# A change to a kernel

A Trainium2 kernel in raw Bass. Each change is traced through the code before it is run; then its result is given, and at the end why.

## The inputs

From the reference program:

~~~python
kernel_name = 'mk_adaln_ffn_d2_seqx_r2_8f540e'
~~~

The reference program's inputs, by name, type and shape:

~~~text
x: float32 [4, 1024, 1024]
fside_BxSxS_0: float32 [4, 1024, 1024]
cond_512: float32 [4, 256]
L0_cond_w: float32 [1024]
L0_cond_u: float32 [1024]
L0_ffn_weight: float32 [1024, 1024]
L0_ffn_scale_weight: float32 [1024]
L0_ffn_bias: float32 [1024]
L1_cond_w: float32 [1024]
L1_cond_u: float32 [1024]
L1_ffn_norm_w: float32 [1024]
L1_ffn_router_w: float32 [32, 1024]
L1_ffn_w1: float32 [32, 1024, 1024]
L1_ffn_w2: float32 [32, 512, 1024]
L1_ffn_sg: float32 [1024, 1024]
L1_ffn_su: float32 [1024, 1024]
L1_ffn_sd: float32 [1024, 1024]
~~~

## The kernel

This version passes the check below. Parts that the changes do not touch are left out, as marked.

~~~python
import concourse.bass as bass
from concourse import mybir
from contextlib import ExitStack
import numpy as np
BATCH, SEQ, CH, COND = 4, 1024, 1024, 256
EXPERTS, TOPK, INNER = 32, 4, 512
SHARED = 1024
P = 128
CB = CH // P
TOK = BATCH * SEQ
TT = TOK // P
BLOCKS = BATCH * CB
HALF = SEQ // 2
# ... lines 14 to 16 left out
FILLS_PER_UNIT = 8
UNITS_PER_HALF = BLOCKS // HALVES
STEPS = FILLS_PER_UNIT * UNITS_PER_HALF
ROUTED_TILES = TOK * TOPK // P + EXPERTS
LIST_TILES = ROUTED_TILES + 2
CAPACITY = TOK // P
COLUMNS = EXPERTS * CAPACITY
PUTS = 4
EARLY = TT - HT
GROUPS = 6
GC = CB * 2 * INNER // 4
HC = GC // 2
# ... lines 29 to 40 stand in the diff
D_AT = {step_d(o): o for o in range(CB)}
def adaln_moe(nc, x_t, side_t, cond, w_all, u_all, lin_sb, norm_w, router_t, shared_w, expert_w, out):
    f32, f32r, bf16 = mybir.dt.float32, mybir.dt.float32r, mybir.dt.bfloat16
    i32, u32 = mybir.dt.int32, mybir.dt.uint32
    ALU, ACT, AX = mybir.AluOpType, mybir.ActivationFunctionType, mybir.AxisListType
    ds = bass.ds
    ratio_dram = nc.dram_tensor("ratio_dram", (BLOCKS * P, SEQ), f32).ap()
    gated_dram = nc.dram_tensor("gated_dram", (BLOCKS * P, SEQ), f32).ap()
    rows_dram = nc.dram_tensor("rows_dram", (TOK + P, CH), f32).ap()
    slots_dram = nc.dram_tensor("slots_dram", (P * COLUMNS, 2), i32).ap()
    split_dram = nc.dram_tensor("split_dram", (STEPS * 2 * P, PIECE), i32).ap()
    ctx = ExitStack()
    with ctx:
        def sb(name, cols, dt=f32):
            return ctx.enter_context(nc.sbuf_tensor(name, [P, cols], dt))
        def sem(name):
            return ctx.enter_context(nc.semaphore(name))
        OP = CB * HALF
        with nc.sbuf_tensor("plain", [P, 6 * OP + 2 * SLOTS * PIECE], f32) as plain:
            plain = plain[:, :]
        halves = sb("halves", 6 * OP + 2 * SLOTS * PIECE, f32r)
# ... lines 62 to 68 left out
        split_part = lambda m, part: split_w[m].rearrange("p (j w c) -> p w j c", j=2, w=2)[:, part]
        C1 = [plain[:, 2 * OP + o * HALF:2 * OP + (o + 1) * HALF] for o in range(CB)]
        ZROWS = plain[:, 0:OP].rearrange("p (t c) -> p t c", t=HT)
        EW = GROUPS * GC
        whi, wlo = ([halves[:, (2 * q + part) * GC:(2 * q + part + 1) * GC] for q in range(GROUPS)] for part in range(2))
        xhi, xlo = halves[:, 2 * EW:2 * EW + 1024], halves[:, 2 * EW + 1024:2 * EW + 2048]
        ahi, alo = halves[:, 2 * EW + 2048:2 * EW + 2560], halves[:, 2 * EW + 2560:2 * EW + 3072]
        SCAN = 8 * SEQ
        part0 = SCAN + OP
        work = sb("work", part0 + 11 * HALF)
        K, X, EK, EKV, W, F, G, N = (work[:, i * SEQ:(i + 1) * SEQ] for i in range(8))
        side_of, x_of = (K, X), (X, K)
# ... lines 81 to 87 stand in the diff
        act = work[:, EW + 2048:EW + 2560]
        slots = work[:, part0 + 7 * HALF:part0 + 11 * HALF].bitcast(i32)
        cols = R[:, 0:LIST_TILES].bitcast(i32)
        no_slots = plain[:, 0:2 * COLUMNS].bitcast(i32)
        RESET, LG, CAND, INCL, SPARE = K, X, EK, F, G
        HOT = [b.bitcast(bf16)[:, i * SEQ:(i + 1) * SEQ] for b in (EKV, W) for i in range(2)]
        chosen = N[:, 0:512].bitcast(bf16)
# ... lines 95 to 99 left out
        acc = sb("acc", TT * EXPERTS)
# ... lines 101 to 105 left out
        decay = sb("decay", 2 * BLOCKS)
        uu = sb("uu", 2 * BLOCKS)
        open_part, past, edge, cap, low = (sb(name, 2 * BLOCKS) for name in ("open_part", "past", "edge", "cap", "low"))
        edge_in = sb("edge_in", 2)
        ww = sb("ww", 2 * CB)
        lsb = sb("lsb", 2 * CB)
        nrm = sb("nrm", CB)
        rw = sb("rw", CB * EXPERTS)
        ident = sb("ident", P)
        ones = sb("ones", P)
        before = sb("before", P, bf16)
        allb = sb("allb", P, bf16)
        tf = sb("tf", BATCH)
        half_tf = sb("half_tf", BATCH)
        neg_gain = sb("neg_gain", BLOCKS)
        cuts = sb("cuts", EXPERTS, i32)
        row_idx = sb("row_idx", 1, i32)
# ... lines 123 to 128 stand in the diff
        ps_cnt = ps[3]
        ps_h, ps_xt, ps_y = ps[0], ps[3], ps[2]
        ps_at = [ps[1][:, 0:256], ps[1][:, 512:768]]
        s = {}
        for name in (
            "k_in x_in ramp consts_in cond_in kc ek ekv euk h_fwd h_edge h_bwd h_all den g_ln g_inv nf n_edge nb "
            "wv_done num newton1 newton2 sig_steps sig_x gated gated_raw ratio ratio_out gated_out "
            "split_hi split_lo split_pe chunk product read_out c_hi c_lo sig1_steps sig1 c1 z sq z_hi z_lo res "
            "z_tr logits sums z_copy z_out mean r_ln r_exp newton_r r_set l_copy l_tr l_acc silu_steps silu_sig "
            "a_hi_s a_lo_s o_tr o_copy o_out prep prep_act masks rt rt_act rt_mask rt_pe cnt_copy "
# ... lines 139 to 141 left out
        ).split():
            s[name] = sem(name)
        ONE_AHEAD = (
            "o_tr o_copy o_out gated w_lo num ratio ratio_out gated_out a_tr w1_read w2_read act_done x_lo y_lo y_hi"
        ).split()
        piece_sem = [[sem(f"piece_in{i}_{j}") for j in range(2)] for i in range(SLOTS)]
        raw_sem = [sem(f"raw_in{m}") for m in range(4)]
# ... lines 149 to 155 stand in the diff
            eng.sem_inc(s["apart"], 1)
        def wait(eng, name, value):
            if not (isinstance(value, int) and value <= 0):
                eng.wait_ge(s[name], value)
        def arrived(h, k):
            return (h * (STEPS // SLOTS) + (k // SLOTS + 1)) * 16
        def cl_arrived(h, c):
# ... lines 163 to 165 left out
        def before_all(h):
            return isinstance(h, int) and h < 0
        def final(h, which=HALVES - 1):
            return isinstance(h, int) and h == which
        def number(step, first):
            return L_AT[step] if first and step < 2 * CB else step - CB
        def products(h, first):
            return [(i, number(i, first)) for i in range(STEPS) if not (first and i in D_AT)]
        def x_added(h, o, first):
            return h * STEPS + (number(step_l(o), first) + 1)
        def summed(h, o):
            return (h + 1) * STEPS + ((o if final(h) else step_d(o)) - CB + 1)
        def scaled_gate(h, j):
            return h * STEPS + (CB + 2 * j + 1)
# ... lines 180 to 185 left out
        staged = lambda q, part: stage[:, q * GC + part.start:q * GC + part.stop]
        def expert_loop(eng, opening, head, tile, close):
# ... lines 188 to 194 left out
            with eng.Fori(1, EXPERTS) as e:
                first = eng.value_load(cuts[0:1, ds(e - 1, 1)], min_val=0, max_val=ROUTED_TILES - 2) + 2
                end = eng.value_load(cuts[0:1, ds(e, 1)], min_val=1, max_val=ROUTED_TILES - 2) + 2
                head(first, e)
                with eng.If(first + 1 < end):
                    with eng.Fori(first + 1, end) as g:
                        tile(g, e)
            close(eng.value_load(cuts[0:1, EXPERTS - 1:EXPERTS], min_val=1, max_val=ROUTED_TILES - 2) + 1)
        def with_halves(eng, unit, fill, tail, alone, weights=lambda: None):
# ... lines 204 to 208 left out
            def last_alone(i):
                fill(-1, STEPS - FILLS_PER_UNIT + i, first=False, prev=False, next_=True)
# ... lines 211 to 214 left out
            for q in range(UNITS_PER_HALF):
                unit(2 * UNITS_PER_HALF + q, q % 2, lambda i: fill(0, q * FILLS_PER_UNIT + i, first=True, prev=False, next_=True))
            with eng.Fori(1, HALVES - 2) as h:
                for q in range(UNITS_PER_HALF):
                    unit(h * UNITS_PER_HALF + (2 * UNITS_PER_HALF + q), q % 2,
                         lambda i: fill(h, q * FILLS_PER_UNIT + i, first=False, prev=True, next_=True))
            for h in range(HALVES - 2, HALVES):
                for i in range(STEPS):
                    fill(h, i, first=False, prev=True, next_=h < HALVES - 1)
            tail()
        @block.sync
        def _(sp):
            for name in ONE_AHEAD:
                sp.sem_inc(s[name], 1)
            for done in split_sem:
                sp.sem_inc(done, 1)
            sp.sem_inc(s["split_pe"], 4)
            sp.sem_inc(s["split_lo"], 2)
            sp.dma_start(ww[:, :], w_all).then_inc(s["cond_in"], 16)
            sp.dma_start(work[:, 0:BATCH * COND], cond.to_broadcast([P, BATCH * COND])).then_inc(s["cond_in"], 16)
            for dst, src in ((uu, u_all), (lsb, lin_sb), (nrm, norm_w), (rw, router_t)):
                sp.dma_start(dst[:, :], src).then_inc(s["consts_in"], 16)
            def load_piece(h, k, step):
                for j in range(2):
                    wait(sp, "chunk" if j == 0 else "product", h * STEPS + (k - SLOTS + 1))
                    sp.dma_start(piece[k % SLOTS][j].bitcast(i32), split_dram[(2 * step + j) * P:(2 * step + j + 1) * P, :])\
                        .then_inc(piece_sem[k % SLOTS][j], 16)
            first_half = [(k, i) for i, k in products(0, True)]
            def next_piece(h, k, first, next_):
                ahead = k + AHEAD
                if ahead < STEPS - CB:
                    load_piece(h, ahead, dict(first_half)[ahead] if first else ahead + CB)
                else:
                    load_piece(h, ahead, ahead - (STEPS - CB) if next_ else step_d(ahead - (STEPS - CB)))
            def load_cl(h, c):
                rows, cols = half_rows(h, c)
                if c < 2:
                    wait(sp, "c1", (h - 1) * CB + (CB - 2 + c + 1))
                else:
                    wait(sp, "c_lo", h * CB + (c - 1))
                sp.wait_ge(s["gated_out"], ((h // 2) * CB + (c + 1)) * 16 + 1)
                sp.dma_start(RL[c % 2], gated_dram[rows, cols]).then_inc(rl_sem[c % 2], 16)
            def load_rl(h, o):
                rows, cols = half_rows(h, o)
                if o < 2:
                    sp.wait_ge(s["c_lo"], h * CB + (CB - 2 + o + 1))
                else:
                    sp.wait_ge(s["c1"], h * CB + (o - 1))
                if o == 0:
                    sp.wait_ge(s["ratio_out"], (h // 2 + 1) * CB * 16 + 1)
# ... lines 265 to 282 stand in the diff
                if final(h, HALVES - 2) and i == 2:
# ... lines 284 to 290 stand in the diff
                sp.dma_start(rows_dram[ds(h * HALF, HALF), :].rearrange("(t p) c -> p t c", p=P), ZROWS).then_inc(s["z_out"], 16)
            def store_zeros():
                sp.wait_ge(s["zero_set"], 1)
                sp.dma_start(rows_dram[TOK:TOK + P, :], SPARE).then_inc(s["zero_out"], 16)
            def store_out(h, o):
                sp.wait_ge(s["o_copy"], h * CB + (o + 2))
                to = out[ds(h * HALF, HALF), o * P:(o + 1) * P].rearrange("(t p) c -> p t c", p=P)
                sp.dma_start(to, RS.rearrange("p (t c) -> p t c", c=P)).then_inc(s["o_out"], 16)
# ... lines 299 to 301 left out
            def load_group(j, q):
                sp.dma_start(stage[:, q * GC:(q + 1) * GC], expert_w[(j * GROUPS + q) * P:(j * GROUPS + q + 1) * P, :])\
                    .then_inc(w_in[q], 16)
            def tail():
                sp.wait_ge(s["cols_set"], 1)
                for o in range(CB):
                    if o + AHEAD < CB:
                        load_piece(HALVES, o + AHEAD - CB, step_d(o + AHEAD))
# ... lines 310 to 313 left out
                sp.wait_ge(s["read_out"], HALVES * STEPS)
# ... lines 315 to 317 left out
            def load_raw(u, m):
                sp.wait_ge(s["split_pe"], u * 4 + (m + 1))
                sp.dma_start(raw_w[m], shared_w[ds((u * 4 + m) * P, P), :]).then_inc(raw_sem[m], 16)
# ... lines 321 to 329 left out
            def weights():
                for m in range(4):
                    sp.wait_ge(split_sem[m], 8 * 16 + 1)
                for k, i in first_half[:AHEAD]:
                    load_piece(0, k, i)
            sp.wait_ge(s["prep"], 1)
            sp.dma_start(K, side_t[0:P, :]).then_inc(s["k_in"], 16)
            sp.wait_ge(s["gated"], 1)
            sp.dma_start(X, x_t[0:P, :]).then_inc(s["x_in"], 16)
            for m in range(4):
                load_raw(0, m)
            with_halves(sp, unit, fill, tail, alone, weights)
            def load_weights(j):
                for q in range(GROUPS):
                    sp.wait_ge(s["w_lo"], (j - 1) * PIECES + (2 * q + 3 if q < 4 else q + 6))
                    sp.dma_start(stage[:, q * GC:(q + 1) * GC],
                                 expert_w[ds((j * GROUPS + q) * P, P), :]).then_inc(w_in[q], 16)
            load_weights(1)
            with sp.Fori(2, EXPERTS) as j:
                load_weights(j)
        @block.gpsimd
        def _(pool):
            pool.memset(ident[:, :], 0.0).then_inc(s["masks"], 1)
# ... lines 353 to 365 stand in the diff
            pool.memset(no_slots, 0).then_inc(s["fill_set"], 1)
            pool.wait_ge(s["fill_set"], 1)
            pool.iota(no_slots.rearrange("p (c w) -> p c w", w=2)[:, :, 0], pattern=[[0, COLUMNS]],
                      base=TOK, channel_multiplier=1).then_inc(s["fill_set"], 1)
            pool.wait_ge(s["fill_set"], 2)
            pool.dma_start(slots_dram.rearrange("(p c) w -> p (c w)", p=P), no_slots).then_inc(s["fill_out"], 16)
            def gather_rows(g):
                at = pool.value_load(cols[0:1, ds(g, 1)], min_val=0, max_val=COLUMNS - 1)
# ... lines 374 to 380 left out
            def add_rows(g):
# ... lines 382 to 387 left out
                pool.indirect_dma_start(out[:, :], bass.IndirectOffsetOnAxis(add_idx[:, :].bitcast(u32), 0),
                                        y, None, compute_op=ALU.add).then_inc(s["y_out"], 16)
# ... lines 390 to 398 left out
            def clip(u, par):
                pool.wait_ge(s["k_in"], (u + 1) * 16)
                wait(pool, "h_fwd", u * 2)
                wait(pool, "ekv", u)
# ... lines 403 to 424 left out
            pool.wait_ge(s["res"], HALVES * CB)
# ... lines 426 to 445 left out
        def _(sc):
# ... lines 447 to 451 left out
            sc.activation(ww[:, :], ww[:, :], ACT.Exp, scale=-1.0).then_inc(s["prep_act"], 1)
            def sigmoid(place, src, steps, n, out_sem, bias=0.0):
                sc.activation(place, src, ACT.Exp, scale=-1.0, bias=bias).then_inc(s[steps], 1)
                sc.wait_ge(s[steps], n * 2 + 1)
                sc.activation(place, place, ACT.Ln, bias=ones[:, 0:1]).then_inc(s[steps], 1)
                sc.wait_ge(s[steps], n * 2 + 2)
                sc.activation(place, place, ACT.Exp, scale=-1.0).then_inc(s[out_sem], 1)
# ... lines 459 to 464 left out
            def load_x(u, par):
                sc.wait_ge(s["wv_done"], 2 * u)
                sc.dma_start(x_of[par], x_t[ds(u % BLOCKS * P, P), :]).then_inc(s["x_in"], 16)
            def unit(u, par, fill):
                fill(0)
                def edges(l):
# ... lines 471 to 473 left out
                    sc.activation(edge_in[:, 0:1], F[:, SEQ - 1:SEQ], ACT.Copy, scale=edge[:, at]).then_inc(s["h_edge"], 1)
                    sc.wait_ge(s["nf"], u * 2 + l + 1)
                    apart(sc)
                    sc.activation(edge_in[:, 1:2], G[:, SEQ - 1:SEQ], ACT.Copy, scale=edge[:, at]).then_inc(s["n_edge"], 1)
                def euk(l):
# ... lines 479 to 483 left out
                    sc.activation(W, side_of[par], ACT.Exp, bias=uu[:, ds(u + l * BLOCKS, 1)]).then_inc(s["euk"], 1)
                def inverse(l):
# ... lines 486 to 490 left out
                    sc.activation(N, F, ACT.Ln).then_inc(s["g_ln"], 1)
# ... lines 492 to 494 left out
                    sc.activation(N, N, ACT.Exp, scale=-1.0).then_inc(s["g_inv"], 1)
# ... lines 496 to 498 left out
                sigmoid(x_of[par], x_of[par], "sig_steps", u, "sig_x")
# ... lines 500 to 534 left out
            def silu(h, j):
                k = CB + 2 * j
                sc.wait_ge(s["product"], h * STEPS + (k + 1))
                wait(sc, "read_out", h * STEPS + k)
                sigmoid(SG, bank(k % 4), "silu_steps", h * CB + j, "silu_sig")
            def act_hi(h, j):
                sc.wait_ge(s["read_out"], scaled_gate(h, j) + 1)
                if j == 0:
                    wait(sc, "product", h * STEPS + CB)
# ... lines 544 to 547 left out
                sc.activation(RS, OUT_BANK, ACT.Copy).then_inc(s["o_copy"], 1)
            def rows_copy(h, o):
                sc.wait_ge(s["z_tr"], h * CB + (o + 1))
                sc.activation(ZROWS[:, :, o * P:(o + 1) * P], Z_BANK.rearrange("p (t c) -> p t c", t=HT), ACT.Copy)\
                    .then_inc(s["z_copy"], 1)
            def fill(h, i, first, prev, next_):
                if prev and i == 0:
# ... lines 555 to 561 stand in the diff
                            wait(sc, "sums", h * CB + o)
                            sc.activation(SQ, C1[o], ACT.Square).then_inc(s["sq"], 1)
                    for o in range(CB):
# ... lines 565 to 579 stand in the diff
                        rows_copy(h, CB - 1)
                        sc.wait_ge(s["logits"], (h + 1) * CB)
                        sc.wait_ge(s["z_lo"], h * CB + (CB - 1))
                        sc.activation(Z0[0:EXPERTS, :], LOGIT_BANK[0:EXPERTS, :], ACT.Copy).then_inc(s["l_copy"], 1)
                    for j in range(CB):
                        if i == step_g(j) + 1:
                            silu(h, j)
                    for j in range(CB - 1):
                        if i == step_g(j) + 2:
# ... lines 589 to 595 stand in the diff
                            if c == 0 and before_all(h):
                                sc.wait_ge(s["fill_out"], 16)
                            sc.activation(chi[:, c * HALF:(c + 1) * HALF], RL[c % 2], ACT.Copy).then_inc(s["c_hi"], 1)
                if final(h, HALVES - 2) and i == 2 * CB + 6:
                    weigh_choices(0, EARLY, 1)
                if final(h) and i == 2 * CB + 5:
                    weigh_choices(EARLY, TT, 3)
# ... lines 603 to 606 left out
            def tail():
                act_hi(HALVES - 1, CB - 1)
                sc.wait_ge(s["z_out"], 16 * HALVES)
                for o in range(CB):
                    if o == 4:
                        sc.wait_ge(s["product"], HALVES * STEPS - CB)
# ... lines 613 to 618 left out
                sc.wait_ge(s["product"], HALVES * STEPS)
                for q in range(4, GROUPS):
                    split_part_hi(0, q, parts(q)[0])
            def split_x(g, after=True):
                if after:
                    sc.wait_ge(s["w1_read"], (g - 1) * 4 + 5)
                sc.wait_ge(s["x_tr"], g + 1)
                sc.activation(xhi, ps_xt[:, :], ACT.Copy).then_inc(s["x_hi"], 1)
            def split_part_hi(j, q, part):
# ... lines 628 to 634 stand in the diff
            sc.wait_ge(s["prep"], PREP + 3)
            sc.activation(past[:, :], open_part[:, :], ACT.Ln).then_inc(s["prep_act"], 1)
            sc.wait_ge(s["prep"], PREP + 8)
            side_exp(0)
            with_halves(sc, unit, fill, tail, alone)
            def split_weights(j, q, g):
                sc.wait_ge(s["w1_read"] if q < 4 else s["w2_read"],
                           (g - 1) * 4 + (q + 2) if q < 4 else (g - 1) * 2 + (q - 2))
                for part in parts(q):
                    split_part_hi(j, q, part)
# ... lines 645 to 651 left out
            def weigh(g):
# ... lines 653 to 655 left out
                sc.activation(y[:, 0:512], ps_y[:, 0:512], ACT.Copy, scale=gain_of(g)).then_inc(s["y_hi"], 1)
# ... lines 657 to 681 left out
        def _(ve):
# ... lines 683 to 686 left out
            ve.tensor_scalar(half_tf[:, :], tf[:, :], 0.5, 0.5, ALU.mult, ALU.add).then_inc(s["prep"], 1)
            for b in range(BATCH):
                ve.tensor_scalar(neg_gain[:, b * CB:(b + 1) * CB], tf[:, b:b + 1].to_broadcast([P, CB]), -0.2, -0.8,
                                 ALU.mult, ALU.add).then_inc(s["prep"], 1)
# ... lines 691 to 697 left out
            ve.tensor_scalar(open_part[:, :], decay[:, :], -1.0, 1.0, ALU.mult, ALU.add).then_inc(s["prep"], 1)
            ve.wait_ge(s["prep"], PREP + 1)
            ve.scalar_tensor_tensor(open_part[:, :], decay[:, :], 1.0, open_part[:, :], ALU.add, ALU.mult).then_inc(s["prep"], 1)
# ... lines 701 to 712 left out
            def unit(u, par, fill):
# ... lines 714 to 717 left out
                for l in range(2):
# ... lines 719 to 721 left out
                    ve.tensor_tensor_scan(F, d, EK, 0.0, ALU.mult, ALU.add).then_inc(s["h_fwd"], 1)
                    if l == 0:
                        ve.wait_ge(s["ekv"], u + 1)
                    ve.tensor_tensor_scan(G, d, EKV, 0.0, ALU.mult, ALU.add).then_inc(s["nf"], 1)
                    ve.wait_ge(s["h_fwd"], n + 1)
                    ve.wait_ge(s["h_edge"], n + 1)
                    ve.tensor_tensor_scan(F[:, ::-1], d, F[:, ::-1], edge_in[:, 0:1], ALU.mult, ALU.add).then_inc(s["h_bwd"], 1)
# ... lines 729 to 731 left out
                    ve.scalar_tensor_tensor(F, W, cap[:, at], F, ALU.min, ALU.add).then_inc(s["h_all"], 1)
# ... lines 733 to 737 left out
                    ve.tensor_tensor_scan(G[:, ::-1], d, G[:, ::-1], edge_in[:, 1:2], ALU.mult, ALU.add).then_inc(s["nb"], 1)
# ... lines 739 to 741 left out
                    ve.tensor_tensor(G, G, W, ALU.add).then_inc(s["num"], 1)
# ... lines 743 to 769 left out
            def rank(t0, t1, choices):
                n, at = t1 - t0, tiles_of(t0, t1)
                logits, cand = LG[:, at], CAND[:, at]
                by_t = lambda a: a.rearrange("p (t o) -> p t o", o=1).to_broadcast([P, n, EXPERTS])
                if choices[0] == 0:
                    done(ve.tensor_copy(te(logits), acc3[:, t0:t1, :]))
                for k in choices:
                    top, mark, hot = tops[:, k * TT + t0:k * TT + t1], marks[:, k * TT + t0:k * TT + t1], HOT[k][:, at]
                    done(ve.reduce_max(top, te(logits), axis=AX.X))
                    done(ve.tensor_tensor(te(cand), te(logits), by_t(top), ALU.is_equal))
# ... lines 780 to 782 left out
                    done(ve.scalar_tensor_tensor(logits, hot, -1e30, logits, ALU.mult, ALU.add))
            def rank_start():
# ... lines 785 to 787 left out
                done(ve.tensor_scalar(rev, rampf, -1.0, float(EXPERTS), ALU.mult, ALU.add))
# ... lines 789 to 792 left out
            def rank_end(t0, t1):
# ... lines 794 to 798 left out
                done(ve.tensor_tensor(chosen[:, at], HOT[0][:, at], HOT[1][:, at], ALU.add))
                done(ve.tensor_tensor(chosen[:, at], chosen[:, at], HOT[2][:, at], ALU.add))
                ve.tensor_tensor(chosen[:, at], chosen[:, at], HOT[3][:, at], ALU.add).then_inc(s["rt_mask"], 1)
# ... lines 802 to 810 left out
            def count_before(t0, t1, phase):
# ... lines 812 to 817 left out
                done(ve.tensor_tensor_scan(INCL[:, at], RESET[:, at], LG[:, at], 0.0, ALU.mult, ALU.add))
# ... lines 819 to 822 left out
                else:
                    done(ve.tensor_tensor(needed, base, totals, ALU.add))
            def place_start(t0, t1, phase):
                n, at = t1 - t0, tiles_of(t0, t1)
                ve.wait_ge(s["rt_pe"], 2 * phase + 2)
                done(ve.tensor_tensor(te(CAND[:, at]), te(ps_cnt[:, 0:n * EXPERTS]),
                                      LG[:, at].rearrange("p (e t) -> p t e", t=n), ALU.add))
                if phase:
                    done(ve.tensor_tensor(te(CAND[:, at]), te(CAND[:, at]), per_e(base, n), ALU.add))
# ... lines 832 to 835 left out
            def place_end(t0, t1):
# ... lines 837 to 839 left out
                done(ve.tensor_scalar(column, choice, 1.0 / P, -(P - 1) / (2.0 * P), ALU.mult, ALU.add))
                done(ve.tensor_scalar(column, column, 12582912.0, None, ALU.add))
                done(ve.tensor_scalar(column, column, -12582912.0, None, ALU.add))
                done(ve.tensor_scalar(choice, choice, float(COLUMNS), float(COLUMNS), ALU.mult, ALU.add))
                done(ve.scalar_tensor_tensor(choice, column, 1.0 - P * COLUMNS, choice, ALU.mult, ALU.add))
                done(ve.scalar_tensor_tensor(choice, marks3[:, :, t0:t1], -float(CAPACITY), choice, ALU.mult, ALU.add))
                ve.tensor_copy(where.rearrange("p (t k) -> p t k", k=TOPK)[:, t0:t1, :],
                               choice.rearrange("p k t -> p t k")).then_inc(s["entry_ready"], 1)
            def set_bounds():
# ... lines 849 to 856 left out
                done(ve.tensor_tensor_scan(ends, rampf, small, 0.0, ALU.mult, ALU.add))
                done(ve.tensor_tensor(opens, ends, small, ALU.subtract))
                done(ve.tensor_scalar(ends, ends, -2.0, None, ALU.add))
# ... lines 860 to 867 left out
            def list_pair():
                done(ve.tensor_scalar(pair[:, P + 1:P + EXPERTS], small[:, 0:EXPERTS - 1], -1.0, float(CAPACITY), ALU.mult, ALU.add))
# ... lines 870 to 875 left out
            def list_end():
                ve.wait_ge(s["rt_pe"], 6)
                done(ve.tensor_tensor(rampg, ps_cnt[:, 512:512 + LIST_TILES], rampg, ALU.add))
                done(ve.tensor_scalar(rampg, rampg, float(COLUMNS - 1), None, ALU.min))
                ve.tensor_copy(cols, rampg).then_inc(s["cols_set"], 1)
# ... lines 881 to 930 left out
            def await_product(h, k):
                ve.wait_ge(s["product"], h * STEPS + (k + 1))
            def gated_up(h, j):
# ... lines 934 to 937 left out
                ve.tensor_tensor(T, bank(k % 4), SG, ALU.mult).then_inc(s["read_out"], 1)
                ve.wait_ge(s["read_out"], scaled_gate(h, j))
                await_product(h, k + 1)
                wait(ve, "a_lo_s", h * CB + j)
                if j == 0:
                    ve.wait_ge(s["o_tr"], h * CB + 1)
                ve.tensor_tensor(OV, bank((k + 1) % 4), T, ALU.mult).then_inc(s["read_out"], 1)
            def split_act_lo(h, j):
                ve.wait_ge(s["a_hi_s"], h * CB + (j + 1))
                part = slice(j * HALF, (j + 1) * HALF)
                ve.tensor_tensor(alo_s[:, part], OV, ahi_s[:, part].bitcast(f32), ALU.subtract).then_inc(s["a_lo_s"], 1)
            def split_z_lo(h, o):
                ve.wait_ge(s["z_hi"], h * CB + (o + 1))
                part = slice(o * HALF, (o + 1) * HALF)
                ve.tensor_tensor(zlo[:, part], Z[o % 2], zhi[:, part].bitcast(f32), ALU.subtract).then_inc(s["z_lo"], 1)
            def split_c_lo(h, c):
                ve.wait_ge(s["c_hi"], h * CB + (c + 1))
                part = slice(c * HALF, (c + 1) * HALF)
                ve.tensor_tensor(clo[:, part], RL[c % 2], chi[:, part].bitcast(f32), ALU.subtract).then_inc(s["c_lo"], 1)
            def down(h, o, k, hk):
                await_product(hk, k)
                if o == 0:
                    ve.wait_ge(s["a_lo_s"], (h + 1) * CB)
# ... lines 961 to 967 stand in the diff
                ve.wait_ge(s["mean"], h + 1)
                steps = h * 2
                ve.scalar_tensor_tensor(SG, R, -0.5, R, ALU.mult, ALU.mult).then_inc(s["newton_r"], 1)
                ve.wait_ge(s["newton_r"], steps + 1)
                ve.tensor_tensor(SG, SG, SQ, ALU.mult).then_inc(s["newton_r"], 1)
# ... lines 973 to 994 stand in the diff
                            ve.wait_ge(rl_sem[o % 2], rl_arrived(h, o))
                            ve.tensor_tensor(C1[o], SG, RL[o % 2], ALU.mult).then_inc(s["c1"], 1)
                        if prev and i == step_d(o) + 1:
                            down(h - 1, o, number(step_d(o), False), h)
# ... lines 999 to 1006 stand in the diff
                        if i == step_d(o) + 1:
# ... lines 1008 to 1017 stand in the diff
                                       Z_BANK.rearrange("p (t e) -> p t e", t=HT)[:, :, 0:EXPERTS]).then_inc(s["l_acc"], 1)
                    for j in range(CB - 1):
                        if i == step_g(j) + 2:
                            gated_up(h, j)
                        if i == step_g(j) + 3:
# ... lines 1023 to 1029 stand in the diff
                    ve.wait_ge(s["ek"], BLOCKS + 1)
                    ve.wait_ge(s["x_in"], 16 * (BLOCKS + 1))
                if final(h, HALVES - 2):
                    route_early(i)
                if final(h):
                    route_last(i)
            def tail():
# ... lines 1037 to 1042 left out
                    down(HALVES - 1, o, o - CB, HALVES)
                for q in range(4, GROUPS):
                    split_part_lo(0, q, 0)
            def split_part_lo(j, q, i):
                part = parts(q)[i]
                ve.wait_ge(s["w_hi"], j * PIECES + (2 * q + i + 1 if q < 4 else q + 5))
                ve.tensor_tensor(wlo[q][:, part], staged(q, part), whi[q][:, part].bitcast(f32), ALU.subtract).then_inc(s["w_lo"], 1)
# ... lines 1050 to 1056 stand in the diff
                    split_part_lo(j, q, i)
            def gate_up(g, a):
                ve.wait_ge(s["silu_done"], g * 2 + a + 1)
                part = act[:, a * 256:a * 256 + 256]
                ve.tensor_tensor(part, ps_h[:, a * 512 + 256:a * 512 + 512], part, ALU.mult).then_inc(s["act_done"], 1)
            def split_act(g, a):
                ve.wait_ge(s["a_hi"], g * 2 + a + 1)
# ... lines 1064 to 1085 left out
                split_weights(j, 4)
                split_weights(j, 5)
            def close(g):
                weigh(g - 1)
                split_act(g, 0)
                split_act(g, 1)
                weigh(g)
# ... lines 1093 to 1099 stand in the diff
                    pe.wait_ge(s["split_hi"], u * 4 + (m + 1))
                    pe.wait_ge(s["split_lo"], u * 4 + (m + 1))
                    for j in range(2):
                        part = slice(j * HALF, (j + 1) * HALF)
                        pe.matmul(ps[m % 2][:, part], ident[:, :], raw_w[m][:, part], start=True, stop=False)
                        last = pe.matmul(ps[m % 2][:, part], neg_ident,
                                         split_w[m][:, 2 * j * HALF:(2 * j + 1) * HALF].bitcast(f32), start=False, stop=True)
                    last.then_inc(s["split_pe"], 1)
            pe.wait_ge(s["split_lo"], 2 * UNITS_PER_HALF * 4 + 2)
            def product(h, k, hi, lo, ready, at):
                wait(pe, "read_out", h * STEPS + (k - 3))
                for j in range(2):
                    pe.wait_ge(piece_sem[k % SLOTS][j], arrived(h, k))
                    chunk = piece[k % SLOTS][j]
                    for c in range(CB // 2 * j, CB // 2 * (j + 1)):
                        if ready:
                            pe.wait_ge(s[ready], at + (c + 1))
                        part = slice(c * HALF, (c + 1) * HALF)
                        col = c % (CB // 2) * P
                        w_hi, w_lo = chunk[:, col:col + P], chunk[:, HALF + col:HALF + col + P]
                        for w, op in ((w_hi, hi), (w_hi, lo), (w_lo, hi)):
                            last = pe.matmul(bank(k % 4), w, op[:, part],
                                             start=(c == 0 and w is w_hi and op is hi), stop=(c == CB - 1 and w is w_lo))
                    last.then_inc(s["chunk" if j == 0 else "product"], 1)
            def square_sums(h, o):
                pe.wait_ge(s["sq"], h * CB + (o + 1))
                if o == 0:
                    wait(pe, "mean", h)
                    if final(h):
                        pe.wait_ge(s["entry_ready"], 1)
                pe.matmul(SUM_BANK, ones[:, :], SQ, start=(o == 0), stop=(o == CB - 1)).then_inc(s["sums"], 1)
            def by_token(h, o):
                pe.wait_ge(s["z"], h * CB + (o + 1))
                wait(pe, "z_copy", h * CB + o)
                if o == 0:
                    wait(pe, "l_acc", h)
                    wait(pe, "l_copy", h)
                for t in range(HT):
                    last = pe.transpose(Z_BANK[:, t * P:(t + 1) * P], Z[o % 2][:, t * P:(t + 1) * P], ident[:, :])
                last.then_inc(s["z_tr"], 1)
                pe.matmul(LOGIT_BANK[0:EXPERTS, :], rw[:, o * EXPERTS:(o + 1) * EXPERTS], Z[o % 2], start=(o == 0), stop=(o == CB - 1))\
                    .then_inc(s["logits"], 1)
            def logits_by_token(h):
                pe.wait_ge(s["l_copy"], h + 1)
                pe.wait_ge(s["z_copy"], h * CB + CB)
                for t in range(HT):
                    last = pe.transpose(Z_BANK[:, t * P:(t + 1) * P], Z0[:, t * P:(t + 1) * P], ident[:, :])
                last.then_inc(s["l_tr"], 1)
# ... lines 1148 to 1153 left out
            def count_chosen(t0, t1, phase, before_each):
                if before_each:
                    pe.wait_ge(s["cnt_copy"], phase + 1)
                else:
# ... lines 1158 to 1161 left out
                    pe.wait_ge(s["mean"], HALVES - 1 + phase)
# ... lines 1163 to 1182 left out
            def half(h, first):
                ks = dict(products(h, first))
                for i in range(STEPS):
                    if i in ks:
                        if i >= 2 * CB:
                            product(h, ks[i], zhi, zlo, "z_lo" if i == 2 * CB else None, h * CB)
                        elif i in L_AT:
                            product(h, ks[i], chi, clo, "c_lo" if i == 0 else None, h * CB)
# ... lines 1191 to 1199 stand in the diff
                            by_token(h, o)
                    if i == 2 * CB:
                        logits_by_token(h)
                    if final(h, HALVES - 2):
                        if i == 2 * CB + 6:
                            count_chosen(0, EARLY, 0, False)
                        if i == 2 * CB + 9:
# ... lines 1207 to 1228 left out
            def transpose_act(g, a):
                pe.wait_ge(s["act_done"], g * 2 + a + 2)
                wait(pe, "a_lo", (g - 1) * 2 + a + 1)
# ... lines 1232 to 1286 left out
            pe.wait_ge(s["read_out"], HALVES * STEPS)
            pe.wait_ge(s["o_copy"], HALVES * CB + 1)
            expert_loop(pe, opening, head, tile, close)
def kernel(x, fside_BxSxS_0, cond_512, L0_cond_w, L0_cond_u, L0_ffn_weight, L0_ffn_scale_weight, L0_ffn_bias,
# ... lines 1291 to 1295 left out
    by_partition = lambda v: a(v).reshape(CB, P).T
    blocks = lambda v: np.ascontiguousarray(a(v).transpose(0, 2, 1)).reshape(BLOCKS * P, SEQ)
    w1 = a(L1_ffn_w1).reshape(-1, 2, 4, P, 2, 2, 256).transpose(0, 5, 1, 3, 2, 4, 6).reshape(-1, 4, P, GC)
    w2 = a(L1_ffn_w2).reshape(-1, 2, 2, P, CH).transpose(0, 1, 3, 2, 4).reshape(-1, 2, P, GC)
    pieces = lambda v: v.reshape(CB, P, CB, P).transpose(2, 1, 0, 3).reshape(CB, P, PIECE)
    lin, gate, up, down = pieces(a(L0_ffn_weight).T), pieces(a(L1_ffn_sg)), pieces(a(L1_ffn_su)), pieces(a(L1_ffn_sd))
    steps = {}
    for o in range(CB):
        steps[step_l(o)], steps[step_d(o)], steps[step_g(o)], steps[step_g(o) + 1] = lin[o], down[o], gate[o], up[o]
    shared_w = np.stack([steps[i] for i in range(STEPS)]).reshape(STEPS * P, PIECE)
    expert_w = np.concatenate([w1, w2], 1).reshape(-1, GC)
    arrays = {
        "x_t": blocks(x),
# ... lines 1309 to 1321 left out
    out = nc.dram_tensor("out", (TOK + P, CH), mybir.dt.float32, kind="ExternalOutput").ap()
    adaln_moe(nc, *ins, out)
    r = run_bass_kernel_spmd(nc, [arrays], core_ids=[0])
    return r.results[0]["out"][:TOK].reshape(BATCH, SEQ, CH)
~~~

## The check

Each version is built for the chip and then run in the instruction-level simulator with its race detector on. The run must end, and the outputs must be finite and agree with the reference within bounds. A version can fail by a data race, a semaphore race, a deadlock, NaN or inf, wrong values, a read of memory that it has not written, or a refusal by the build. The simulator fills memory that was never written with NaN and refuses most reads of bytes that still belong to an earlier tile.

## Change 1, to the kernel above

~~~diff
--- before.py
+++ after.py
@@ -29,12 +29,32 @@
 PIECES = 10
 SLOTS = 4
 AHEAD = SLOTS - 1
+STEP_L = (0, 1, 2, 4, 6, 8, 10, 11)
+STEP_D = (3, 5, 7, 9, 12, 13, 14, 15)
+TURN_AT = (5, 7, 9, 11, 13, 14, 15, 17)
+COPY_AT = (6, 8, 10, 12, 14, 15, 17, 18)
+SQUARE_AT = (3, 4, 5, 7, 9, 11, 13, 13)
+SUM_AT = (5, 5, 6, 8, 10, 12, 13, 14)
+R_AT = 2 * CB - 1
 def step_l(o):
-    return 0 if o == 0 else 2 * o - 1
+    return STEP_L[o]
+def step_d(o):
+    return STEP_D[o]
 def square_step(o):
-    return step_l(o) + 3 if o < CB - 1 else 2 * CB - 1
-def step_d(o):
-    return 2 * o + 2 if o < CB - 1 else 2 * CB - 1
+    return SQUARE_AT[o]
+def sum_step(o):
+    return SUM_AT[o]
+def turn_step(o):
+    return TURN_AT[o]
+def copy_step(o):
+    return COPY_AT[o]
+def store_step(o):
+    return COPY_AT[o] + 1
+C_LOAD = (22, 22, 23, 24, 25, 26, 27, 29)
+C_HIGH = (23, 24, 25, 26, 27, 28, 29, 30)
+C_LOW = (24, 25, 26, 27, 28, 29, 30, 31)
+C_LOAD_ALONE = (24, 24, 25, 26, 27, 28, 29, 30)
+C_ALONE = (24, 25, 26, 27, 28, 29, 30, 31)
 def step_g(j):
     return 2 * CB + 2 * j
 L_AT = {step_l(o): o for o in range(CB)}
@@ -81,7 +101,7 @@
         RES = work[:, SCAN:part0]
         neg_ident = RES[:, 0:P]
         Z0, Z1, SQ, RS, OV, R, SG, XL0, XL1, RL0, RL1 = (work[:, part0 + i * HALF:part0 + (i + 1) * HALF] for i in range(11))
-        XL, RL, Z, T = [XL0, XL1], [RL0, RL1], [Z0, Z1], SQ
+        XL, RL, Z, T = [Z0, Z1, XL0, XL1], [RL0, RL1], [Z0, Z1], SQ
         stage = work[:, 0:EW]
         hx = work[:, EW:EW + 1024]
         y = work[:, EW + 1024:EW + 2048]
@@ -123,6 +143,7 @@
         add_idx = sb("add_idx", 1, i32)
         ramp = sb("ramp", EXPERTS, i32)
         lsb_neg = sb("lsb_neg", CB)
+        eps = sb("eps", 1)
         ps = [ctx.enter_context(nc.psum_tensor(f"ps{i}", [P, 1024], f32)) for i in range(4)]
         bank = lambda i: ps[i // 2][:, (i % 2) * 512:(i % 2) * 512 + 512]
         Z_BANK, OUT_BANK, SUM_BANK, LOGIT_BANK = (bank(i) for i in range(4, 8))
@@ -149,7 +170,7 @@
         split_sem = [sem(f"split_out{m}") for m in range(4)]
         rl_sem = [sem(f"rl_in{i}") for i in range(2)]
         put_sem = [sem(f"put_out{i}") for i in range(PUTS)]
-        xl_sem = [sem(f"xl_in{i}") for i in range(2)]
+        xl_sem = [sem(f"xl_in{i}") for i in range(4)]
         w_in = [sem(f"w_in{q}") for q in range(GROUPS)]
         block = ctx.enter_context(nc.Block())
         def apart(eng):
@@ -265,18 +286,20 @@
                 sp.dma_start(RL[o % 2], ratio_dram[rows, cols]).then_inc(rl_sem[o % 2], 16)
             def load_xl(h, o):
                 rows, cols = half_rows(h, o)
-                wait(sp, "res", h * CB + (o - 1))
-                sp.dma_start(XL[o % 2], x_t[rows, cols]).then_inc(xl_sem[o % 2], 16)
+                if o < 2:
+                    wait(sp, "l_tr", h)
+                wait(sp, "res", h * CB + (o - 3))
+                sp.dma_start(XL[o % 4], x_t[rows, cols]).then_inc(xl_sem[o % 4], 16)
             def fill(h, i, first, prev, next_):
                 if not before_all(h) and any(i == a for a, _ in products(h, first)):
                     next_piece(h, number(i, first), first, next_)
                 if not before_all(h):
                     for o in range(CB):
-                        if i == step_l(o):
+                        if i == (step_d(o - 4) + 1 if o >= 4 else o // 2):
                             load_xl(h, o)
-                        if i == step_l(o):
+                        if i == (step_l(o - 2) + 2 if o >= 2 else o):
                             load_rl(h, o)
-                        if prev and i == step_d(o) + 4:
+                        if prev and i == store_step(o):
                             store_out(h - 1, o)
                     if i == 2 * CB + 2:
                         store_rows(h)
@@ -284,7 +307,7 @@
                     store_zeros()
                 if next_:
                     for c in range(CB):
-                        if i == STEPS - CB + max(c - 1, 0):
+                        if i == (C_LOAD_ALONE if before_all(h) else C_LOAD)[c]:
                             load_cl(h + 1, c)
             def store_rows(h):
                 sp.wait_ge(s["z_copy"], h * CB + CB)
@@ -353,13 +376,14 @@
             pool.memset(allb[:, :], 1.0).then_inc(s["masks"], 1)
             pool.memset(before[:, :], 1.0).then_inc(s["masks"], 1)
             pool.memset(ones[:, :], 1.0).then_inc(s["masks"], 1)
-            pool.wait_ge(s["masks"], 4)
+            pool.memset(eps[:, :], 1e-6).then_inc(s["masks"], 1)
+            pool.wait_ge(s["masks"], 5)
             pool.affine_select(out=ident[:, :], in_=ident[:, :], compare_op=ALU.not_equal, fill=1.0,
                                base=0, pattern=[[-1, P]], channel_multiplier=1).then_inc(s["masks"], 1)
             pool.affine_select(out=before[:, :], in_=before[:, :], compare_op=ALU.is_gt, fill=0.0,
                                base=0, pattern=[[1, P]], channel_multiplier=-1).then_inc(s["masks"], 1)
             pool.memset(neg_ident, 0.0).then_inc(s["masks"], 1)
-            pool.wait_ge(s["masks"], 7)
+            pool.wait_ge(s["masks"], 8)
             pool.affine_select(out=neg_ident, in_=neg_ident, compare_op=ALU.not_equal, fill=-1.0,
                                base=0, pattern=[[-1, P]], channel_multiplier=1).then_inc(s["masks"], 1)
             pool.iota(ramp[:, :], pattern=[[1, EXPERTS]], base=0, channel_multiplier=0).then_inc(s["ramp"], 1)
@@ -555,7 +579,7 @@
                     act_hi(h - 1, CB - 1)
                 if not before_all(h):
                     for o in range(CB):
-                        if prev and i == step_d(o) + 3:
+                        if prev and i == copy_step(o):
                             out_copy(h - 1, o)
                         if i == square_step(o):
                             sc.wait_ge(s["c1"], h * CB + (o + 1))
@@ -565,15 +589,16 @@
                         if i == step_l(o) + 1:
                             sc.wait_ge(s["read_out"], x_added(h, o, first))
                             wait(sc, "c1", h * CB + o)
-                            sigmoid(SG, XL[o % 2], "sig1_steps", h * CB + o, "sig1", bias=lsb_neg[:, o:o + 1])
-                    if i == 2 * CB:
-                        sc.wait_ge(s["mean"], h + 1)
-                        sc.activation(R, SQ, ACT.Ln).then_inc(s["r_ln"], 1)
+                            sigmoid(SG, XL[o % 4], "sig1_steps", h * CB + o, "sig1", bias=lsb_neg[:, o:o + 1])
+                    if i == R_AT:
+                        sc.wait_ge(s["sums"], h * CB + CB)
+                        sc.activation(R, SUM_BANK, ACT.Ln, bias=eps[:, :], scale=1.0 / CH).then_inc(s["r_ln"], 1)
                         sc.wait_ge(s["r_ln"], h + 1)
                         sc.activation(R, R, ACT.Exp, scale=-0.5).then_inc(s["r_exp"], 1)
+                    if i == 2 * CB:
                         for o in range(CB):
                             sc.wait_ge(s["z"], h * CB + (o + 1))
-                            sc.wait_ge(s["res"], h * CB + CB)
+                            sc.wait_ge(s["res"], h * CB + (o + 1))
                             sc.activation(zhi[:, o * HALF:(o + 1) * HALF], Z[o % 2], ACT.Copy).then_inc(s["z_hi"], 1)
                             if o:
                                 rows_copy(h, o - 1)
@@ -589,7 +614,7 @@
                             act_hi(h, j)
                 if next_:
                     for c in range(CB):
-                        if i == STEPS - CB + c:
+                        if i == (C_ALONE if before_all(h) else C_HIGH)[c]:
                             sc.wait_ge(rl_sem[c % 2], cl_arrived(h + 1, c))
                             if c == 0 and not before_all(h):
                                 sc.wait_ge(s["z_out"], (h + 1) * 16)
@@ -628,7 +653,7 @@
                 sc.wait_ge(w_in[q], (j + 1) * 16)
                 sc.activation(whi[q][:, part], staged(q, part), ACT.Copy).then_inc(s["w_hi"], 1)
             sc.wait_ge(s["consts_in"], 64)
-            sc.wait_ge(s["masks"], 4)
+            sc.wait_ge(s["masks"], 5)
             sc.activation(lsb_neg[:, :], lsb[:, CB:2 * CB], ACT.Copy, scale=-1.0).then_inc(s["prep_act"], 1)
             sc.wait_ge(s["prep_act"], 4)
             sc.preload_act_table_set("natural_log_exp_and_others")
@@ -961,7 +986,7 @@
                 ve.wait_ge(s["o_tr"], h * CB + (o + 1))
                 ve.wait_ge(s["res"], h * CB + (o + 1))
                 ve.tensor_tensor(OV, bank(k % 4), RES[:, o * HALF:(o + 1) * HALF], ALU.add).then_inc(s["read_out"], 1)
-            def normalize(h):
+            def root(h):
                 ve.wait_ge(s["sums"], h * CB + CB)
                 ve.tensor_scalar(SQ, SUM_BANK, 1.0 / CH, 1e-6, ALU.mult, ALU.add).then_inc(s["mean"], 1)
                 ve.wait_ge(s["r_exp"], h + 1)
@@ -973,22 +998,25 @@
                 ve.wait_ge(s["newton_r"], steps + 2)
                 ve.scalar_tensor_tensor(R, SG, 1.5, R, ALU.add, ALU.mult).then_inc(s["r_set"], 1)
                 ve.wait_ge(s["r_set"], h + 1)
-                for o in range(CB):
-                    if o < 2:
-                        wait(ve, "l_tr", h)
-                    else:
-                        ve.wait_ge(s["z_lo"], h * CB + (o - 1))
-                        ve.wait_ge(s["logits"], h * CB + (o - 1))
-                    ve.scalar_tensor_tensor(Z[o % 2], C1[o], nrm[:, o:o + 1], R, ALU.mult, ALU.mult).then_inc(s["z"], 1)
-                    if o:
-                        split_z_lo(h, o - 1)
-                split_z_lo(h, CB - 1)
+            def normalize(h, o):
+                if o < 2:
+                    wait(ve, "l_tr", h)
+                else:
+                    ve.wait_ge(s["z_lo"], h * CB + (o - 1))
+                    ve.wait_ge(s["logits"], h * CB + (o - 1))
+                ve.scalar_tensor_tensor(Z[o % 2], C1[o], nrm[:, o:o + 1], R, ALU.mult, ALU.mult).then_inc(s["z"], 1)
+                if o:
+                    split_z_lo(h, o - 1)
             def fill(h, i, first, prev, next_):
                 if prev and i == 0:
                     gated_up(h - 1, CB - 1)
                 if prev and i == 1:
                     split_act_lo(h - 1, CB - 1)
                 if not before_all(h):
+                    if i == 2 * CB:
+                        root(h)
+                        normalize(h, 0)
+                        normalize(h, 1)
                     for o in range(CB):
                         if i == step_l(o) + 2:
                             ve.wait_ge(s["sig1"], h * CB + (o + 1))
@@ -999,8 +1027,8 @@
                         if i == step_l(o) + 1:
                             k = number(step_l(o), first)
                             await_product(h, k)
-                            ve.wait_ge(xl_sem[o % 2], (h * (CB // 2) + (o // 2 + 1)) * 16)
-                            ve.scalar_tensor_tensor(XL[o % 2], bank(k % 4), lsb[:, o:o + 1], XL[o % 2], ALU.mult, ALU.add)\
+                            ve.wait_ge(xl_sem[o % 4], (h * (CB // 4) + (o // 4 + 1)) * 16)
+                            ve.scalar_tensor_tensor(XL[o % 4], bank(k % 4), lsb[:, o:o + 1], XL[o % 4], ALU.mult, ALU.add)\
                                 .then_inc(s["read_out"], 1)
                     for o in range(CB):
                         part = slice(o * HALF, (o + 1) * HALF)
@@ -1008,10 +1036,12 @@
                             if prev:
                                 ve.wait_ge(s["read_out"], summed(h - 1, o))
                             ve.wait_ge(s["c1"], h * CB + (o + 1))
-                            ve.scalar_tensor_tensor(RES[:, part], XL[o % 2], lsb[:, CB + o:CB + o + 1], C1[o],
+                            ve.scalar_tensor_tensor(RES[:, part], XL[o % 4], lsb[:, CB + o:CB + o + 1], C1[o],
                                                     ALU.add, ALU.add).then_inc(s["res"], 1)
                     if i == 2 * CB:
-                        normalize(h)
+                        for o in range(2, CB):
+                            normalize(h, o)
+                        split_z_lo(h, CB - 1)
                     if i == 2 * CB + 2:
                         ve.wait_ge(s["l_tr"], h + 1)
                         ve.tensor_copy(acc[:, ds(h * (HT * EXPERTS), HT * EXPERTS)].rearrange("p (t e) -> p t e", t=HT),
@@ -1023,7 +1053,7 @@
                             split_act_lo(h, j)
                 if next_:
                     for c in range(CB):
-                        if i == STEPS - CB + c:
+                        if i == (C_ALONE if before_all(h) else C_LOW)[c]:
                             split_c_lo(h + 1, c)
                 if final(h, HALVES - 2) and i == 0:
                     ve.memset(SPARE, 0.0).then_inc(s["zero_set"], 1)
@@ -1050,7 +1080,7 @@
             def split_x(g):
                 ve.wait_ge(s["x_hi"], g + 1)
                 ve.tensor_tensor(xlo, ps_xt[:, :], xhi.bitcast(f32), ALU.subtract).then_inc(s["x_lo"], 1)
-            ve.wait_ge(s["masks"], 8)
+            ve.wait_ge(s["masks"], 9)
             with_halves(ve, unit, fill, tail, lambda u, i: None)
             def split_weights(j, q):
                 for i in range(len(parts(q))):
@@ -1093,7 +1123,7 @@
             expert_loop(ve, opening, head, tile, close)
         @block.tensor
         def _(pe):
-            pe.wait_ge(s["masks"], 8)
+            pe.wait_ge(s["masks"], 9)
             pe.wait_ge(s["consts_in"], 64)
             with pe.Fori(0, 2 * UNITS_PER_HALF) as u:
                 for m in range(4):
@@ -1191,9 +1221,9 @@
                         else:
                             product(h, ks[i], ahi_s, alo_s, "a_lo_s" if D_AT[i] == 0 else None, (h - 1) * CB)
                     for o in range(CB):
-                        if i == square_step(o):
+                        if i == sum_step(o):
                             square_sums(h, o)
-                        if not first and i == step_d(o) + (2 if o < CB - 2 else 1):
+                        if not first and i == turn_step(o):
                             out_by_token(h - 1, o)
                     if i == 2 * CB - 1:
                         for o in range(CB):
~~~

### Trace

1. The hunks in order:
 - Schedule tables replace the formulas for `step_l`, `step_d`, `square_step`. New tables cover sums, turns, copies, stores, C loads and C splits, plus `R_AT` = 15.
 - `XL` becomes four buffers `[Z0, Z1, XL0, XL1]`. `eps` is a new [P,1] tensor, and `xl_sem` grows to four.
 - SP: `load_xl` waits `l_tr` and `res` at `o - 3`. Load and store steps move.
 - Pool: one more `masks` increment, with waits 5, 8 and 9.
 - ScalarE: `R` is now computed from `SUM_BANK` with `eps`, at step 15. `z_hi` waits `res` per block.
 - VectorE: `normalize` is split into `root` plus per-block calls, and `XL` indices are mod 4.
 - PE: `sum_step` and `turn_step`.

2. Constants: HALVES = 8, CB = 8, UNITS_PER_HALF = 4, STEPS = 32. L steps 0,1,2,4,6,8,10,11 and D steps 3,5,7,9,12,13,14,15 cover 0..15 once each. `shared_w` is packed through the same functions, so weights match their steps. `read_out` is incremented at product step + 1 for both kinds, one per step, so its count keeps product order. `summed` and `x_added` both use `number`, so they follow.

3. `masks`: the memsets of ident, allb, before, ones and eps give 5. Two selects and the `neg_ident` memset give 8, and the last select gives 9. ScalarE waits 5, VectorE and PE wait 9. `eps` is written before `masks` 5, so its read is covered. It costs 4 bytes per partition before padding.

4. `XL` recycling. Block 4 goes into Z0: `wait(sp, "res", h * CB + 1)` means `res(0)` has read Z0. Blocks 5, 6, 7 wait 2, 3, 4, likewise correct. At half h, block 0 waits 8h-3 (block 4 of the previous half), block 2 waits 8h-1, block 3 waits 8h. `xl_sem[o % 4]` is awaited at (2h + o//4 + 1)*16, two loads per half on each, and the second load follows a consumer that waited for the first.

5. Can block 1's load into Z1 overwrite Z1 before `split_z_lo(h-1, 7)` reads it? `l_tr` follows `l_copy`, which waits only 7 of the 8 `z_lo`. But SP, in steps 17..31 of the earlier half, waits in `load_piece` for products past k = 8. PE's product at step 16 waits `z_lo` up to h*CB + 8. That chain closes it. Z1's other readers, `z_hi(7)` and `by_token(7)`, precede `l_tr`.

6. Does `normalize(h, 0)` overwrite an x still needed? Z0 held block 4, whose `res` is at VectorE step 13; Z1 held block 5, step 14. `root` and `normalize` run at 16. `res(7)` comes after them, but reads XL[3] = XL1. The sigmoid reads are covered because `c1` waits `sig1`. No overwrite.

7. Deadlock trace in a non-first half. SP step 4: `load_xl(4)` waits `res(0)`, at VectorE step 4, after `down(0)` on the step 3 product, loaded earlier by SP. ScalarE square(1) at step 4 waits `sums` 1, issued by PE at step 5. PE there needs only earlier reads and square(0), and turn(0) needs `down(0)` at VectorE step 4. sum(1) then finds square(1).
 Middle: squares 6 and 7 at ScalarE 13 wait PE sum(6), which follows turn(4), which waits `down(4)` at VectorE 13, issued before `c1(7)`. It progresses.
 Last: turn(6) at 15, then `down(7)` at VectorE 16, turn(7) at PE 17, copy(7) at 18, store(7) at 19. `gated_up(h, 0)` at 18 waits `o_tr` 8h+1, which is turn(7). It closes.

8. C loads: load c (c >= 2) at SP step 21+c waits `c_lo(c-2)` at VectorE step 22+c, whose last product piece was issued by SP step 18+c. No cycle. For half 1, c = 7 now waits at step 29 for `gated_out` of unit 15, formerly at step 30. The store's place in the ScalarE unit is left out (lines 500 to 534), so this rests undecided. The alone tables keep the old steps.

9. `z_hi(o)` now waits `res` o+1, not 8. The alias of `zhi` is left out. The passing code already let `z_hi(o)` run before later `normalize` calls read later C1 blocks, so only C1[o] can be at stake, and its two readers are exactly `z(o)` and `res(o)`.

10. `SUM_BANK` = bank(6). Formerly VectorE read it in `ve.tensor_scalar(SQ, SUM_BANK, ...)`, raised `mean`, and ScalarE waited `mean` and read SQ. Now ScalarE does `sc.wait_ge(s["sums"], h * CB + CB)` and `sc.activation(R, SUM_BANK, ACT.Ln, ...)`. VectorE's `root` still does `ve.wait_ge(s["sums"], h * CB + CB)` and reads the same bank. Is there any order between the two reads? VectorE waits `r_exp` only after issuing its read. ScalarE no longer waits `mean` before its own read. With h = 0, both are released by `sums` = 8. The preceding VectorE work, `res(5)` and `res(6)`, does not need that value, nor does ScalarE have other work at step 15, so both can be parked on one semaphore and start together.
 Both read all 128 partitions and all 512 columns. The Trainium skill's PSUM page says two different engines on one bank and quadrant at once raise `PSUM_COLLISION`, ScalarE read against VectorE read included, with colliding readers mostly getting wrong data. The removed `mean` wait was what kept them apart. This suspicion stays open as a fault.

11. Other uses of that bank: sum(0) of the next half waits `mean` and a square that ScalarE issues after its Ln, so that write is ordered. The counting matmuls come after step 16's products, which depend on `z_lo`, hence on `r_exp`. SQ is written by `mean` after PE's last sum. The Newton step still waits `mean` and `r_exp`. R's former readers were awaited through `z`.

12. Weighing: buffer recycling and the traced step order hold. The bank meeting of step 10 occurs in every half, with no semaphore between the reads. Two reads alone do not alter data in a plain byte-level race, which leaves some chance that the check tolerates them. By the hardware rule it is a PSUM bank conflict, first met in half 0 at step 15/16. The unseen `gated_out` placement ranks below it. The forecast is a bank conflict on `SUM_BANK`.

Verdict before the run: it fails with a data race (chance of passing: 42 in 100).

### Result

The version failed with a data race.

~~~text
PsumBankConflict: PSUM bank conflict (core 0): DVE READ(ps3) and the earlier Activation READ(ps3) both use PSUM bank 6, partitions 0-31, and nothing orders them: the earlier instruction is Activation instruction #322 and engine DVE is only synchronized with Activation instructions through #321.
Prior Instruction I-2964 : ACT Activation wait:S[sums]>=8 out=[dt.float32@work_set+14848:[[17920, 128], [1, 512]]] in=[dt.float32@ps3_set:[[1024, 128], [1, 512]], dt.float32@eps_set:[[1, 128], [1, 1]], 0.0009765625, 0] func=ActivationFunctionType.Ln  update:S[r_ln]++1
Current Instruction I-5342 : DVE TensorScalarPtr wait:S[sums]>=8 out=[dt.float32@work_set+13312:[[17920, 128], [1, 512]]] in=[dt.float32@ps3_set:[[1024, 128], [1, 512]], 0.0009765625, 0.000001] op0=AluOpType.mult reverse0=False op1=AluOpType.add reverse1=False apply_transpose=False is_tensor_scalar_addr=False is_scalar_tensor_tensor=False is_tensor_tensor_scan=False negate_second_output=False  update:S[mean]++1
~~~

## Trying a fix

Step 10 found it. ACT I-2964 (#322), raising `r_ln`, and DVE I-5342, raising `mean`, both wait only `sums` 8 before reading `ps3` bank 6. DVE knows ACT through #321. Making `root` wait `r_ln` orders the reads and keeps ScalarE's early direct read.

~~~diff
--- before.py
+++ after.py
@@ -989,4 +989,5 @@
             def root(h):
                 ve.wait_ge(s["sums"], h * CB + CB)
+                ve.wait_ge(s["r_ln"], h + 1)
                 ve.tensor_scalar(SQ, SUM_BANK, 1.0 / CH, 1e-6, ALU.mult, ALU.add).then_inc(s["mean"], 1)
                 ve.wait_ge(s["r_exp"], h + 1)
~~~

`r_ln` rises once per half, so h + 1 names this half's Ln. That Ln, at step 15, needs nothing from `root`, so no cycle arises. The next `r_ln` increment follows new `sums`, which follow `mean` and so this wait. PE's reuse of bank 6 through `mean` now follows both reads. The first stop may have hidden the undecided earlier C load of step 8 or a fault in later halves, which is the main risk. Chance of passing: 77 in 100.

The patched version passed the check.

The pass confirms that `ve.wait_ge(s["r_ln"], h + 1)` closes no cycle and that nothing hidden behind the first stop fails the check; the patched version was not run on a chip. The patch cures the fault. It gives up only the overlap of VectorE's mean read with ScalarE's Ln. The `sums` wait beside it is now implied by `r_ln` and harmless. No other place needs mending.

## Why change 1 failed

The deciding rule is in the Trainium skill's PSUM page: two engines that use one bank and quadrant need an order, even for two reads. In the passing kernel Ln read SQ in SBUF after `mean`, so VectorE alone read the bank for this step.

A chip would be harmed where the reads overlap: the same page reports PSUM_COLLISION and mostly wrong data for colliding ScalarE and VectorE reads (this kernel on a chip: not run).

The trace in hindsight. The forecast of the trace was right, by the real cause; step 10 decided it.

Step 2: "`summed` and `x_added` both use `number`". Only `x_added` does; `summed` uses `step_d(o) - CB + 1`, or `o - CB + 1` in the final half. It follows the new tables all the same.

Step 7: "squares 6 and 7 at ScalarE 13 wait PE sum(6)". Square 6 waits `sums` h*CB + 6, which is sum(5) at PE step 12; only square 7 waits sum(6).

Step 8: "load c (c >= 2) at SP step 21+c". This holds for c = 2 to 6; c = 7 is at 29.

Step 9: "its two readers are exactly `z(o)` and `res(o)`". C1[o] has a third reader, `sc.activation(SQ, C1[o], ACT.Square)`; PE raises `sums` only after waiting `sq`, and ScalarE waits `sums` h*CB + CB before `z_hi`, so the missed reader adds no fault.

Step 10: "The removed `mean` wait was what kept them apart". Before the change there was no second read of bank 6 here; Ln read SQ.

The result settles step 12's doubt whether two reads are tolerated. The pass of the patched version, with the same tables, shows that step 8's left-out `gated_out` placement does not fail the check.

To carry over. When a change makes an engine read a PSUM bank directly, check that semaphores order that read against every other engine's accesses to the same bank and 32-partition quadrants, reads included; a shared wait on PE's semaphore orders neither reader against the other.
